# A change to a kernel

A Trainium2 kernel in raw Bass for eight cores. Each change is traced through the code before it is run; then its result is given, and at the end why.

## The inputs

From the reference program:

~~~python
kernel_name = 'mk_seq_postln_d1_jaxref_1024_be1316'
def setup_inputs(seed: int = 0):
    np.random.seed(seed)
    _w = jnp.asarray
    def _L0_attn_setup():
        import jax, jax.numpy as jnp
        import numpy as np
        SEQ_LEN = 2048
        DIM_EMB = 1024
        DIM_K = 1024
        DIM_V = 1024
        BATCH = 4
        key = jax.random.key(seed)
        kx, kq, kk, kv, ko = jax.random.split(key, 5)
        s = DIM_EMB ** (-0.5)
        return {'x': jax.random.normal(kx, (BATCH, SEQ_LEN, DIM_EMB), dtype=jnp.float32), 'Wq': jax.random.normal(kq, (DIM_EMB, DIM_K), dtype=jnp.float32) * s, 'Wk': jax.random.normal(kk, (DIM_EMB, DIM_K), dtype=jnp.float32) * s, 'Wv': jax.random.normal(kv, (DIM_EMB, DIM_V), dtype=jnp.float32) * s, 'Wo': jax.random.normal(ko, (DIM_V, DIM_V), dtype=jnp.float32) * DIM_V ** (-0.5)}
    _L0_attn_in = _L0_attn_setup()
    def _L0_ffn_setup():
        import jax, jax.numpy as jnp
        import numpy as np
        D_MODEL, D_FF, RANK = (1024, 4096, 256)
        B, S = (4, 4096)
        key = jax.random.key(seed)
        ks = jax.random.split(key, 7)
        return {'x': jax.random.normal(ks[0], (B, S, D_MODEL), dtype=jnp.float32), 'U1': jax.random.normal(ks[1], (D_MODEL, RANK), dtype=jnp.float32) * 0.02, 'V1': jax.random.normal(ks[2], (RANK, D_FF), dtype=jnp.float32) * 0.02, 'b1': jnp.zeros((D_FF,), dtype=jnp.float32), 'U2': jax.random.normal(ks[3], (D_FF, RANK), dtype=jnp.float32) * 0.02, 'V2': jax.random.normal(ks[4], (RANK, D_MODEL), dtype=jnp.float32) * 0.02, 'b2': jnp.zeros((D_MODEL,), dtype=jnp.float32)}
    _L0_ffn_in = _L0_ffn_setup()
    _d = {
        "L0_attn_x": _L0_attn_in["x"],
        "L0_attn_Wq": _L0_attn_in["Wq"],
        "L0_attn_Wk": _L0_attn_in["Wk"],
        "L0_attn_Wv": _L0_attn_in["Wv"],
        "L0_attn_Wo": _L0_attn_in["Wo"],
        "L0_ffn_U1": _L0_ffn_in["U1"],
        "L0_ffn_V1": _L0_ffn_in["V1"],
        "L0_ffn_b1": _L0_ffn_in["b1"],
        "L0_ffn_U2": _L0_ffn_in["U2"],
        "L0_ffn_V2": _L0_ffn_in["V2"],
        "L0_ffn_b2": _L0_ffn_in["b2"],
    }
    _x0 = _d["L0_attn_x"]
    _d["L0_attn_x"] = jax.random.normal(jax.random.fold_in(jax.random.key(seed), 1), (4, 8192, 1024), dtype=_x0.dtype)
    del _x0
    return _d
~~~

## The kernel

This version passes the check below. Parts that the changes do not touch are left out, as marked.

~~~python
import numpy as np
import contextlib
import concourse.bass as bass
import concourse.mybir as mybir
from concourse.bass_utils import run_bass_kernel_spmd
F32 = mybir.dt.float32
BF16 = mybir.dt.bfloat16
AF = mybir.ActivationFunctionType
ALU = mybir.AluOpType
AX = mybir.AxisListType
SCALE = 1.0 / 32.0
EPS = 1e-5
NEG = -1.0e30
NG = 8
LAST = NG - 1
# ... lines 16 to 21 stand in the diff
    return 2 * g + 2
def width(g, c, j):
    return 512 if c < 2 * g else 128 * (j + 1)
# ... lines 25 to 31 stand in the diff
    return "turn_dve" if j % 2 == 0 or (c == 0 and ffn_before(g)) else "turn_act"
def final_at(g):
# ... lines 34 to 39 stand in the diff
    ring, ring_out, acc, acc_out, count = {}, [], {}, [], {}
    def put(number, out, key, by):
        count[by] = count.get(by, 0) + 1
        number[key] = len(out)
        out.append((by, count[by]))
# ... lines 45 to 55 left out
    def turned_x(g, c, js=range(4)):
# ... lines 57 to 59 left out
    def turn(g, c, j):
        put(ring, ring_out, ("t", g, c, j), turn_by(g, c, j))
    def hidden(g):
        for rc in range(2):
            put(acc, acc_out, ("q2", g, rc), "q2_act" if rc == 0 else "q2_dve")
        for fc in range(32):
            put(ring, ring_out, ("h", g, fc), "gelu")
    def final(g, js):
        for j in js:
# ... lines 69 to 75 stand in the diff
    product("m", 1, range(6, 8))
    z(0, range(4))
    for f in range(4, 8):
        z(0, [f])
# ... lines 80 to 87 left out
    for g in range(NG):
        nt = chunks(g)
        order = turn_order(g)
# ... lines 91 to 96 left out
        for c in range(nt - 2):
            for j in range(4):
                turn(g, c + 2, j)
            if ffn_before(g):
                final(g - 1, [j for j in range(4) if final_at(g)[j] == c])
        if ffn_before(g):
# ... lines 103 to 132 stand in the diff
for _g in range(NG):
    for _c, _j in turn_order(_g):
        SCALED[(_g, _c, _j)] = len(SCALED) + 1
def stream_numbers():
    number, units = {}, 0
    used = [("full", RING[("s", 1, 3, 3)] + 1)] * 2 + [("acc", ACC[("av", 1, 7)] + 1)] * 3
    for g in range(2, NG):
# ... lines 140 to 143 left out
        order = [(e, u) for u in range(nu) for e in range(2)]
# ... lines 145 to 153 left out
STREAM, USED = stream_numbers()
# ... lines 155 to 168 left out
CAST = {p: ("cast_act", i + 1) for i, p in enumerate(QK[1::2] + X0[1::2])}
CAST.update({p: ("cast_dve", i + 1) for i, p in enumerate(QK[0::2] + X0[0::2])})
CAST.update({p: ("cast_pool", i + 1) for i, p in enumerate(VO + Y)})
def build_program():
    nc = bass.Bass("TRN2", target_bir_lowering=False)
    xt_d = nc.dram_tensor("xt", [16, 128, 4096], F32, kind="ExternalInput")
    xn_d = nc.dram_tensor("xn", [8, 8, 128, 1024], F32, kind="ExternalInput")
    xo_d = nc.dram_tensor("xo", [32, 128, 1024], F32, kind="ExternalInput")
    xg_d = nc.dram_tensor("xg", [8, 128, 1024], F32, kind="ExternalInput")
# ... lines 178 to 180 left out
    wo_d = nc.dram_tensor("wo", [1024, 1024], F32, kind="ExternalInput")
# ... lines 182 to 189 left out
    out_d = nc.dram_tensor("out", [32, 128, 1024], F32, kind="ExternalOutput")
# ... lines 191 to 194 left out
    with ctx:
        E = ctx.enter_context
        P = E(nc.sbuf_tensor("p_sb", [128, 32768], BF16))
        ring = E(nc.sbuf_tensor("x_ring", [128, SLOTS * 4096], BF16))
        wvo = E(nc.sbuf_tensor("wvo", [128, 8192], BF16))
        wf = E(nc.sbuf_tensor("wf", [128, 16384], BF16))
        u1_sb = E(nc.sbuf_tensor("u1_sb", [128, 2048], BF16))
        v2_sb = E(nc.sbuf_tensor("v2_sb", [128, 2048], BF16))
        zt = E(nc.sbuf_tensor("zt", [128, 4096], BF16))
        ot = E(nc.sbuf_tensor("ot", [128, 4096], BF16))
        x1 = E(nc.sbuf_tensor("x1", [128, 4096], F32))
        p1_sb = E(nc.sbuf_tensor("p1_sb", [128, 1024], BF16))
        q2_sb = E(nc.sbuf_tensor("q2_sb", [128, 1024], BF16))
        b2_sb = E(nc.sbuf_tensor("b2_sb", [128, 1024], F32))
        b1_sb = E(nc.sbuf_tensor("b1_sb", [128, 32], F32))
        msk = E(nc.sbuf_tensor("msk", [128, 256], BF16))
        idb = E(nc.sbuf_tensor("idb", [128, 128], BF16))
# ... lines 212 to 218 left out
        recip = E(nc.sbuf_tensor("recip", [128, 4], F32))
# ... lines 220 to 224 left out
        Y0, YR, XT1 = 8192, 16384, 16384
        wqt = P[:, 0:8192]
        wkt = P[:, 8192:16384]
        wvt = P[:, 16384:24576]
# ... lines 229 to 234 stand in the diff
        h_sb = ot
        wf32, ring32, wvo32, P32 = wf.bitcast(F32), ring.bitcast(F32), wvo.bitcast(F32), P.bitcast(F32)
        ot32, u132, v232 = ot.bitcast(F32), u1_sb.bitcast(F32), v2_sb.bitcast(F32)
        const32 = q2_sb.bitcast(F32)
        ps = [E(nc.psum_tensor(f"ps{i}", [128, 512], F32)) for i in range(8)]
        psb = [p.bitcast(BF16) for p in ps]
        S = lambda name: E(nc.semaphore(name))
        s_full, s_acc, s_unit = S("full"), S("acc"), S("unit")
        s_nm, s_nmf, s_fac, s_scaled = S("nm"), S("nmf"), S("fac"), S("scaled")
        s_x16, s_u2 = S("x16"), S("u2")
        s_mv1, s_rs1, s_mv2, s_rs2, s_ln2 = S("mv1"), S("rs1"), S("mv2"), S("rs2"), S("ln2")
        out_of = {n: S("o_" + n) for n in (
# ... lines 247 to 254 left out
        d_out = [S(f"d_out{g}") for g in range(NG)]
# ... lines 256 to 268 left out
        def row(g, j):
            if g == 1:
                return P32[:, XT1 // 2 + j * 1024:XT1 // 2 + (j + 1) * 1024]
            if g == LAST:
                at = slot(STREAM[("v", g, 5, 1) if j < 2 else ("v", g, 6, 0)]) * 2048 + (j % 2) * 1024
                return ring32[:, at:at + 1024]
            return x1[:, j * 1024:(j + 1) * 1024]
        def half(g, j, h):
            return row(g, j)[:, h * 512:(h + 1) * 512]
# ... lines 278 to 298 left out
        def cast_done(eng, piece):
            by, val = CAST[piece]
            eng.wait_ge(cast_by[by], val)
        def halves(a, h):
            return a.rearrange("p (k f) -> p k f", k=2)[:, :, h * 512:(h + 1) * 512]
        def cast_to(piece):
# ... lines 305 to 311 left out
            if what == "o":
                at = h * 4096 + k * 512
# ... lines 314 to 318 left out
        def cast_from(eng, piece):
            what, k, h = piece
            src, sem, val = staged(piece)
# ... lines 322 to 326 left out
            if what == "y" and k >= 4:
                tile_full(eng, ("w", 0, 7))
            return src if h is None else src.rearrange("p (k f) -> p k f", k=2)
        def turned_to(g, c, j, h):
            t, cols, at = (ring, SLOTS * 4096, 0) if g == 0 else (P, 32768, XT1)
# ... lines 332 to 337 stand in the diff
                return ps[RING[key] % RB]
            eng.wait_ge(s_acc, ACC[key] + 1)
            return ps[RB + ACC[key] % 2]
        blk = E(nc.Block("main"))
        @blk.gpsimd
        def _(g):
            def cast(p):
                src = cast_from(g, p)
                g.tensor_copy(cast_to(p), src).then_inc(cast_by["cast_pool"], 1)
# ... lines 347 to 358 left out
            def norm2(gi):
                for j in range(4):
                    rstd_of(4 + j, s_mv2, s_rs2, 4 * gi + j + 1)
            g.memset(mhalf[:, :], -0.5)
            g.drain().then_inc(s_const, 1)
# ... lines 364 to 372 left out
            g.dma_start(out=b1_sb[:, :], in_=b1_d.ap()[:, :]).then_inc(d_v1, 16)
            for rc in range(2):
                g.dma_start(out=v2_sb[:, rc * 1024:(rc + 1) * 1024],
                            in_=v2_d.ap()[rc * 128:(rc + 1) * 128, :]).then_inc(d_v2, 16)
            g.dma_start(out=b2_sb[:, :], in_=b2_d.ap()[:, :]).then_inc(d_v2, 16)
# ... lines 378 to 380 left out
            for rc in range(2):
                g.dma_start(out=v1_sb[:, rc * 4096:(rc + 1) * 4096],
                            in_=v1_d.ap()[rc * 128:(rc + 1) * 128, :]).then_inc(d_v1, 16)
# ... lines 384 to 391 left out
            for gi in range(NG):
                norm1(gi)
                if gi + 2 < NG:
                    g.wait_ge(s_full, RING[("s", gi + 1, chunks(gi + 1) - 1, 3)] + 1)
                    if gi > 0:
# ... lines 397 to 410 stand in the diff
                n, off = slot_of(key)
                by, val = USED[n - SLOTS]
                s.wait_ge(used_by[by], val)
                return n, off
# ... lines 415 to 428 left out
            def load_piece(piece):
                what, k, h = piece
                dst, sem, val = staged(piece)
                if what in "xy":
                    i = k if what == "x" else 4 + k
                    src = xo_d.ap()[k if what == "x" else 4 + k] if k < 4 else xg_d.ap()[
# ... lines 435 to 441 left out
                s.dma_start(out=dst, in_=src).then_inc(sem, 16)
# ... lines 443 to 507 left out
        def _(t):
            def claim(key):
                if key in RING:
                    n = RING[key]
                    if n >= RB:
                        by, val = RING_OUT[n - RB]
                        t.wait_ge(out_of[by], val)
                    return n % RB
                n = ACC[key]
                if n >= 2:
                    by, val = ACC_OUT[n - 2]
                    t.wait_ge(out_of[by], val)
                return RB + n % 2
            def bank_of(key):
                return RING[key] % RB if key in RING else RB + ACC[key] % 2
            def emptied(key):
                by, val = RING_OUT[RING[key]] if key in RING else ACC_OUT[ACC[key]]
                t.wait_ge(out_of[by], val)
# ... lines 526 to 604 left out
            def values_chunk(g, e, c, ks=range(4)):
# ... lines 606 to 613 left out
                for k in ks:
                    q0 = 0 if c < 2 * g else k * 128
                    p0 = c * 2048 + k * 512
                    mm = t.matmul(ps[b][:, q0:512], vs[:, off + k * step:off + k * step + 128],
# ... lines 618 to 621 left out
                if c == end:
                    mm.then_inc(s_acc, 1)
                elif c % 8 == 7:
                    mm.then_inc(s_unit, 1)
            def turned_x(g, c, js):
                if g == 0:
                    rows, at = ring, 8192 + c * 4096
                else:
                    rows, at = (ring, YR) if c == 0 else (P, Y0)
                for j in js:
                    cast_done(t, ("xy"[g], 4 * c + j, None))
                    for h in range(2):
                        b = claim(("xp", g, c, j, h))
                        for k in range(4):
                            c0 = at + j * 1024 + (h * 4 + k) * 128
                            mm = t.transpose(psb[b][:, k * 128:(k + 1) * 128],
                                             rows[:, c0:c0 + 128], idb[:, :])
                        mm.then_inc(s_full, 1)
# ... lines 640 to 645 stand in the diff
                                emptied(("av", g, e))
                            mm = t.matmul(ps[b][:, :], ot[:, e * 512 + j * 128:e * 512 + (j + 1) * 128],
# ... lines 648 to 655 stand in the diff
                        for k in range(4):
                            c0 = j * 1024 + (h * 4 + k) * 128
                            mm = t.transpose(psb[b][:, k * 128:(k + 1) * 128],
                                             x16[:, c0:c0 + 128], idb[:, :])
                        mm.then_inc(s_full, 1)
            def narrow(g, rc):
                if rc == 0:
                    if g == 0:
                        t.wait_ge(d_u1, 16 * 8)
                    for j in range(4):
                        for h in range(2):
                            emptied(("xt", g, j, h))
                b = claim(("p1", g, rc))
                for k in range(8):
                    mm = t.matmul(ps[b][:, :], u1_sb[:, k * 256 + rc * 128:k * 256 + (rc + 1) * 128],
                                  x1t[:, k * 512:(k + 1) * 512], start=(k == 0), stop=(k == 7))
                mm.then_inc(s_full, 1)
            def hidden_part(g, fc, rc):
                mm = t.matmul(ps[bank_of(("h", g, fc))][:, :],
                              v1_sb[:, rc * 4096 + fc * 128:rc * 4096 + (fc + 1) * 128],
                              p1_sb[:, rc * 512:(rc + 1) * 512], start=(rc == 0), stop=(rc == 1))
                if rc == 1:
                    mm.then_inc(s_full, 1)
            def down(g, fc):
                emptied(("h", g, fc))
                for rc in range(2):
                    b = claim(("q2", g, rc)) if fc == 0 else bank_of(("q2", g, rc))
                    mm = t.matmul(ps[b][:, :], u2_sb[:, fc * 256 + rc * 128:fc * 256 + (rc + 1) * 128],
                                  h_sb[:, (fc % 8) * 512:(fc % 8 + 1) * 512],
                                  start=(fc == 0), stop=(fc == 31))
                    if fc == 31:
# ... lines 687 to 693 stand in the diff
                    emptied(("p1", g, rc))
                    for fc in range(LAG):
                        if rc == 0:
                            claim(("h", g, fc))
                        hidden_part(g, fc, rc)
                if g == 0:
                    t.wait_ge(d_u2, 16 * 4)
                for fc in range(LAG, 32):
                    claim(("h", g, fc))
                    for rc in range(2):
# ... lines 704 to 710 stand in the diff
                if g == 0 and j == 0:
                    t.wait_ge(d_v2, 16 * 3)
# ... lines 713 to 719 stand in the diff
                                      v2_sb[:, rc * 1024 + h * 512:rc * 1024 + (h + 1) * 512],
                                      start=(rc == 0), stop=(rc == 1))
                    mm.then_inc(s_full, 1)
            def turned(g, c):
                for j in range(4):
# ... lines 725 to 731 stand in the diff
                    for e in range(2):
# ... lines 733 to 751 stand in the diff
                        values_chunk(g, e, c)
            m_by_rows(0, range(8))
            m_by_rows(1, range(4))
            for e in range(4, 6):
# ... lines 756 to 760 left out
            for f in range(8):
                if f % 4 == 0:
                    t.wait_ge(out_of["m_act"], 4 + f)
                    t.wait_ge(out_of["m_dve"], 4 + f)
# ... lines 765 to 780 left out
            for g in range(NG):
                if g > 0:
                    sums(g)
                else:
# ... lines 785 to 790 left out
                    t.wait_ge(out_of["w_act"], 8)
                    t.wait_ge(out_of["w_dve"], 8)
                project(g)
                if g < LAST:
                    if g + 1 == LAST:
# ... lines 796 to 821 stand in the diff
                src = tile_full(sc, key)
                sc.activation(dst, src[:, :], AF.Copy, scale=scale).then_inc(out_of[by], 1)
            def exps(g, ti):
                c = score_chunks(g)[ti]
                for i, j in enumerate(row_order(ti)):
# ... lines 827 to 829 left out
                    sc.wait_ge(s_nm, n)
                    k = j * 16 + ti
                    sc.activation(blocks(c, j, w // 128),
                                  b[:, 0:w].rearrange("p (n k) -> p n k", k=128),
                                  AF.Exp, bias=nm[:, k:k + 1], scale=1.0,
                                  accum_out=rs[:, k:k + 1]).then_inc(out_of["exp"], 1)
                    if ti == chunks(g) - 1:
                        sc.wait_ge(s_nmf, 4 * g + j + 1)
                        sc.activation(fac[:, j * 16:j * 16 + ti + 1], nm[:, j * 16:j * 16 + ti + 1],
                                      AF.Exp, bias=nmf[:, j:j + 1], scale=-1.0).then_inc(s_fac, 1)
# ... lines 840 to 847 left out
            def cast(p):
                src = cast_from(sc, p)
                sc.activation(cast_to(p), src, AF.Copy).then_inc(cast_by["cast_act"], 1)
            def turned_x(g, c, js):
                for j in js:
                    if xp_by(j, 0) == "xp_act":
                        tile_full(sc, ("xp", g, c, j, 0))
                        b = psb[RING[("xp", g, c, j, 0)] % RB]
                        sc.activation(turned_to(g, c, j, 0), b[:, 0:512].rearrange("p (n k) -> p n k", k=128),
                                      AF.Copy).then_inc(out_of["xp_act"], 1)
            def turn_out(g, c, j):
                n = width(g, c, j) // 128
                tile_full(sc, ("t", g, c, j))
# ... lines 861 to 875 stand in the diff
                if g == 0:
                    sc.wait_ge(d_v1, 16 * 3)
                for fc in range(32):
                    b = tile_full(sc, ("h", g, fc))
                    if fc >= 8:
                        sc.wait_ge(s_u2, 31 * g + fc - 7)
                    sc.activation(h_sb[:, (fc % 8) * 512:(fc % 8 + 1) * 512], b[:, :],
                                  AF.Gelu_apprx_tanh, bias=b1_sb[:, fc:fc + 1]
# ... lines 884 to 889 stand in the diff
            m_out(0, (0, 2))
            cast(QK[13])
            m_out(0, (4, 6))
            cast(QK[15])
# ... lines 894 to 914 left out
            for g in range(NG):
                nt = chunks(g)
# ... lines 917 to 926 left out
                if g < LAST:
# ... lines 928 to 931 left out
                    if g + 1 == 4:
                        sc.wait_ge(d_out[1], 64)
                    if g + 1 == 6:
                        sc.wait_ge(d_ms, 16)
# ... lines 936 to 952 stand in the diff
                for e in es:
                    src = tile_full(v, ("m", h, e))
                    v.tensor_scalar(m_sb[:, e * 1024 + h * 512:e * 1024 + (h + 1) * 512],
                                    src[:, :], SCALE, None, ALU.mult).then_inc(out_of["m_dve"], 1)
            def w_out(h, e):
                src = tile_full(v, ("w", h, e))
                v.tensor_copy(wvo[:, e * 1024 + h * 512:e * 1024 + (h + 1) * 512], src[:, :]
                              ).then_inc(out_of["w_dve"], 1)
            def cast(p):
                src = cast_from(v, p)
                v.tensor_copy(cast_to(p), src).then_inc(cast_by["cast_dve"], 1)
            def row_max(g, ti, j):
                c = score_chunks(g)[ti]
                src = tile_full(v, ("s", g, ti, j))
                k = j * 16 + ti
                v.tensor_reduce(nm[:, k:k + 1], src[:, 0:width(g, c, j)], AX.X, ALU.max,
                                negate=True).then_inc(s_nm, 1)
                if ti == chunks(g) - 1:
                    v.drain()
                    v.tensor_reduce(nmf[:, j:j + 1], nm[:, j * 16:j * 16 + ti + 1], AX.X, ALU.min
                                    ).then_inc(s_nmf, 1)
            def rescale(g, c, j):
                ti = score_chunks(g).index(c)
                pv = blocks(c, j, width(g, c, j) // 128)
                v.wait_ge(s_fac, 4 * g + j + 1)
                v.tensor_scalar(pv, pv, fac[:, j * 16 + ti:j * 16 + ti + 1], None, ALU.mult
                                ).then_inc(s_scaled, 1)
            def denominators(g):
                vt = lambda a: bass.AP(a, 0, [[64, 128], [16, 4], [1, chunks(g)]])
                v.tensor_tensor(vt(frs), vt(fac), vt(rs), ALU.mult)
                v.drain()
                v.tensor_reduce(den[:, :], vt(frs), AX.X, ALU.add)
                v.drain()
                v.reciprocal(recip[:, :], den[:, :])
            def turn_out(g, c, j):
                n = width(g, c, j) // 128
                tile_full(v, ("t", g, c, j))
                b = psb[RING[("t", g, c, j)] % RB]
                v.tensor_copy(blocks(c, j, n), b[:, 0:n * 128].rearrange("p (n k) -> p n k", k=128)
                              ).then_inc(out_of["turn_dve"], 1)
            def statistics(g, j, col, s_mv):
                v.drain()
                for h in range(2):
                    v.bn_stats(bst[:, j * 12 + h * 6:j * 12 + (h + 1) * 6], half(g, j, h))
                v.drain()
                v.bn_aggr(mv[:, 2 * col:2 * col + 2], bst[:, j * 12:j * 12 + 12])
                v.drain()
                v.tensor_scalar(vpe[:, col:col + 1], mv[:, 2 * col + 1:2 * col + 2], EPS, None,
                                ALU.add).then_inc(s_mv, 1)
            def norm(dst, g, j, col):
                return v.tensor_scalar(dst, row(g, j), mv[:, 2 * col:2 * col + 1], rstd[:, col:col + 1],
                                       ALU.subtract, ALU.mult)
            def ln1_out(g, j):
                v.wait_ge(s_rs1, 4 * g + j + 1)
                norm(x16[:, j * 1024:(j + 1) * 1024], g, j, j).then_inc(s_x16, 1)
            def residual_piece(g, k):
                if k < 4:
                    norm(row(g, k), g, k, k)
                else:
                    if k == 4:
                        v.drain()
                        if g == 0:
                            v.wait_ge(d_v2, 16 * 3)
                    v.tensor_tensor(row(g, k - 4), row(g, k - 4), b2_sb[:, :], ALU.add)
            def ln2_statistics(g, j):
                statistics(g, j, 4 + j, s_mv2)
            def ln2_out(g, j):
                v.wait_ge(s_rs2, 4 * g + j + 1)
                norm(row(g, j), g, j, 4 + j).then_inc(s_ln2, 1)
            def ln2_pieces(g, ks):
                for k in ks:
                    if k < 4:
                        ln2_statistics(g, k)
                    else:
                        ln2_out(g, k - 4)
            def turned_x(g, c, js):
                for j in js:
                    for h in range(2):
                        if xp_by(j, h) == "xp_dve":
                            tile_full(v, ("xp", g, c, j, h))
                            b = psb[RING[("xp", g, c, j, h)] % RB]
# ... lines 1034 to 1044 stand in the diff
                v.tensor_copy(ot[:, e * 512:(e + 1) * 512], src[:, :]).then_inc(out_of["ot_dve"], 1)
            def narrow_out(g, rc):
                src = tile_full(v, ("p1", g, rc))
                v.tensor_copy(p1_sb[:, rc * 512:(rc + 1) * 512], src[:, :]).then_inc(out_of["p1_dve"], 1)
            def narrow_sums_out(g):
                src = tile_full(v, ("q2", g, 1))
                v.tensor_copy(q2_sb[:, 512:1024], src[:, :]).then_inc(out_of["q2_dve"], 1)
            def final_out(g, j):
                for h in range(2):
# ... lines 1054 to 1059 stand in the diff
            cast(QK[14])
            m_out(0, (5, 7))
            cast(X0[0])
            m_out(1, (1, 3))
            cast(X0[2])
# ... lines 1065 to 1076 left out
            for e in range(8):
                if e % 2 == 1:
                    w_out(0, e)
                if e >= 4:
                    turn_out(0, *turn_order(0)[2 * e - 8])
            for e in range(1, 8, 2):
# ... lines 1083 to 1089 stand in the diff
                    narrow_sums_out(g - 1)
                    for c in range(1, nt):
                        for j in (0, 2):
                            turn_out(g, c, j)
                        for j in range(4):
# ... lines 1095 to 1099 left out
                    sums_out(g, 1)
                    ln2_pieces(g - 1, range(0, 3))
                    sums_out(g, 3)
                    ln2_pieces(g - 1, range(3, 6))
# ... lines 1104 to 1170 stand in the diff
           L0_ffn_U1, L0_ffn_V1, L0_ffn_b1, L0_ffn_U2, L0_ffn_V2, L0_ffn_b2):
    x = np.ascontiguousarray(np.asarray(L0_attn_x, dtype=np.float32))
    B, Sq, D = x.shape
    assert (B, Sq, D) == (4, 8192, 1024)
# ... lines 1175 to 1177 left out
    wo = np.ascontiguousarray(np.asarray(L0_attn_Wo, np.float32))
# ... lines 1179 to 1200 left out
        xt = np.ascontiguousarray(kt.transpose(0, 3, 2, 1)).reshape(16, 128, 4096)
# ... lines 1202 to 1218 left out
~~~

## The check

Each version is built for the chip and then run in the instruction-level simulator with its race detector on. The run must end, and the outputs must be finite and agree with the reference within bounds. A version can fail by a data race, a semaphore race, a deadlock, NaN or inf, wrong values, a read of memory that it has not written, or a refusal by the build. The simulator fills memory that was never written with NaN and refuses most reads of bytes that still belong to an earlier tile. The race detector takes semaphore waits and drains, with what follows from them, as order. Queue order serves between TensorE's matmuls and transposes, except in the row-tile case below; on another engine it does not order a compute instruction's write after an earlier compute instruction's read, whatever the distance. It also counts as data races, when nothing orders them, two engines on one PSUM bank and 32-partition quadrant, reads included; two matmuls from different row tiles of one tiling mode into one bank and quadrant; and two Pool instructions in which different Q7 cores both read or both write the same 16 partitions, the cores being counted from each operand's start partition. A wait on an engine's compute instruction covers its earlier compute instructions. Most reads of SBUF or PSUM bytes last written under another tensor's name are refused, padding included.

## Change 1, to the kernel above

~~~diff
--- before.py
+++ after.py
@@ -16,6 +16,7 @@
 RB = 6
 SLOTS = 5
 LAG = 5
+TURNS_AT, NARROW_AT, FINALS_AT = {2: 11, 3: 14}, 23, {0: 39, 1: 43}
 def score_chunks(g):
     return [2 * g, 2 * g + 1] + list(range(2 * g))
 def chunks(g):
@@ -25,7 +26,7 @@
 def row_order(ti):
     return (3, 2, 1, 0) if ti == 0 else (0, 1, 2, 3)
 def ffn_before(g):
-    return 0 < g < LAST
+    return g > 0
 def turn_order(g):
     return [(c, j) for c in range(chunks(g)) for j in range(4)]
 def turn_by(g, c, j):
@@ -34,6 +35,8 @@
     return {0: 0, 1: 1, 2: 2 if g > 1 else "end", 3: "end"}
 def n_units(g):
     return (g + 4) // 4
+def xt_by(g, j, h):
+    return "xt_act" if h == 0 and (g < LAST or j < 2) else "xt_dve"
 def xp_by(j, h):
     return "xp_act" if h == 0 and j < 3 else "xp_dve"
 def psum_numbers():
@@ -69,7 +72,24 @@
             for h in range(2):
                 put(ring, ring_out, ("f", g, j, h), "r2")
     def narrow(g, rc):
-        put(ring, ring_out, ("p1", g, rc), "p1_dve" if g < LAST - 1 else "p1_act")
+        put(ring, ring_out, ("p1", g, rc), "p1_dve")
+    def turn_normed(g, js):
+        for j in js:
+            for h in range(2):
+                put(ring, ring_out, ("xt", g, j, h), xt_by(g, j, h))
+    def last_ffn():
+        for rc in range(2):
+            put(ring, ring_out, ("p1", LAST, rc, 0), "p1_act")
+        for s in range(2):
+            put(acc, acc_out, ("q2", LAST, s), "q2_dve" if s == 0 else "q2_act")
+        for n in range(64):
+            put(ring, ring_out, ("h", LAST, n), "gelu")
+            turn_normed(LAST, [j for j in TURNS_AT if TURNS_AT[j] == n])
+            if n == NARROW_AT:
+                for rc in range(2):
+                    put(ring, ring_out, ("p1", LAST, rc, 1), "p1_dve")
+            final(LAST, [j for j in FINALS_AT if FINALS_AT[j] == n])
+        final(LAST, range(2, 4))
     product("m", 0, range(8), RB)
     product("m", 1, range(6))
     turned_x(0, 0)
@@ -103,30 +123,21 @@
             final(g - 1, [j for j in range(4) if final_at(g)[j] == "end"])
         for j in range(4):
             for h in range(2):
+                if g == LAST and (j, h) == (3, 1):
+                    turn_normed(g, range(2))
                 put(ring, ring_out, ("wo", g, j, h), "x1")
         if g < LAST:
             z(g + 1, range(7))
-        else:
-            hidden(g - 1)
-        for j in range(4):
-            for h in range(2):
-                put(ring, ring_out, ("xt", g, j, h), "xt_act" if h == 0 else "xt_dve")
-        if g < LAST:
+            turn_normed(g, range(4))
             z(g + 1, [7])
             scores(g + 1, range(chunks(g + 1)))
             narrow(g, 0)
             narrow(g, 1)
-            if ffn_before(g + 1):
-                hidden(g)
-                for j in range(4):
-                    turn(g + 1, 0, j)
+            hidden(g)
+            for j in range(4):
+                turn(g + 1, 0, j)
         else:
-            final(g - 1, [0, 1])
-            narrow(g, 0)
-            narrow(g, 1)
-            final(g - 1, [2, 3])
-            hidden(g)
-            final(g, range(4))
+            last_ffn()
     return ring, ring_out, acc, acc_out
 RING, RING_OUT, ACC, ACC_OUT = psum_numbers()
 SCALED = {}
@@ -229,6 +240,7 @@
         wo_sb = P[:, 8192:16384]
         m_sb = P[:, 24576:32768]
         x16 = P[:, 0:4096]
+        h_last = P[:, 4096:8192]
         v1_sb = wf[:, 0:8192]
         u2_sb = wf[:, 8192:16384]
         x1t = ot
@@ -332,6 +344,8 @@
             return bass.AP(t, at + c * 4096 + h * 2048 + j * 128, [[cols, 128], [512, 4], [1, 128]])
         def turned_row(j, h):
             return bass.AP(x1t, h * 2048 + j * 128, [[4096, 128], [512, 4], [1, 128]])
+        def last_q2(s):
+            return bass.AP(q2_sb, s * 256, [[1024, 128], [512, 2], [1, 256]])
         def tile_full(eng, key):
             if key in RING:
                 eng.wait_ge(s_full, RING[key] + 1)
@@ -397,14 +411,11 @@
                         cast_xt(2 * gi + 4)
                         cast_xt(2 * gi + 5)
                     cast_xn(gi + 2)
-                if gi == LAST - 1:
-                    continue
-                for n in [gi] if gi < LAST else [LAST - 1, LAST]:
-                    norm2(n)
-                    if n < LAST:
-                        for j in range(4):
-                            g.wait_ge(s_ln2, 4 * n + j + 1)
-                            g.dma_start(out=out_d.ap()[4 * n + j], in_=row(n, j)).then_inc(d_out[n], 16)
+                norm2(gi)
+                if gi < LAST:
+                    for j in range(4):
+                        g.wait_ge(s_ln2, 4 * gi + j + 1)
+                        g.dma_start(out=out_d.ap()[4 * gi + j], in_=row(gi, j)).then_inc(d_out[gi], 16)
         @blk.sync
         def _(s):
             def claim(key):
@@ -640,6 +651,8 @@
             def project(g):
                 for j in range(4):
                     for h in range(2):
+                        if g == LAST and (j, h) == (3, 1):
+                            turn_normed(g, range(2))
                         b = claim(("wo", g, j, h))
                         for e in range(8):
                             if j == 0 and h == 0:
@@ -648,8 +661,8 @@
                                           wvo[:, e * 1024 + h * 512:e * 1024 + (h + 1) * 512],
                                           start=(e == 0), stop=(e == 7))
                         mm.then_inc(s_full, 1)
-            def turn_normed(g):
-                for j in range(4):
+            def turn_normed(g, js):
+                for j in js:
                     t.wait_ge(s_x16, 4 * g + j + 1)
                     for h in range(2):
                         b = claim(("xt", g, j, h))
@@ -687,7 +700,62 @@
                         mm.then_inc(s_acc, 1)
                 if fc < 31:
                     mm.then_inc(s_u2, 1)
-            def ffn(g, turning):
+            def narrow_half(s):
+                for j in (2 * s, 2 * s + 1):
+                    for h in range(2):
+                        emptied(("xt", LAST, j, h))
+                for rc in range(2):
+                    b = claim(("p1", LAST, rc, s))
+                    for k in range(8):
+                        at = k * 512 + s * 256
+                        mm = t.matmul(ps[b][:, 0:256], u1_sb[:, k * 256 + rc * 128:k * 256 + (rc + 1) * 128],
+                                      x1t[:, at:at + 256], start=(k == 0), stop=(k == 7))
+                    mm.then_inc(s_full, 1)
+            def hidden_half(n, rc):
+                s, fc = n // 32, n % 32
+                at = rc * 512 + s * 256
+                mm = t.matmul(ps[bank_of(("h", LAST, n))][:, 0:256],
+                              v1_sb[:, rc * 4096 + fc * 128:rc * 4096 + (fc + 1) * 128],
+                              p1_sb[:, at:at + 256], start=(rc == 0), stop=(rc == 1))
+                if rc == 1:
+                    mm.then_inc(s_full, 1)
+            def down_half(n):
+                s, fc = n // 32, n % 32
+                emptied(("h", LAST, n))
+                b = claim(("q2", LAST, s)) if fc == 0 else bank_of(("q2", LAST, s))
+                for rc in range(2):
+                    mm = t.matmul(ps[b][:, rc * 256:(rc + 1) * 256],
+                                  u2_sb[:, fc * 256 + rc * 128:fc * 256 + (rc + 1) * 128],
+                                  h_last[:, (n % 8) * 512:(n % 8) * 512 + 256],
+                                  start=(fc == 0 and rc == 0), stop=(fc == 31 and rc == 1))
+                mm.then_inc(s_acc if fc == 31 else s_u2, 1)
+            def last_ffn():
+                narrow_half(0)
+                for rc in range(2):
+                    emptied(("p1", LAST, rc, 0))
+                    for n in range(LAG):
+                        if rc == 0:
+                            claim(("h", LAST, n))
+                        hidden_half(n, rc)
+                for n in range(LAG, 64):
+                    if n == 32:
+                        for rc in range(2):
+                            emptied(("p1", LAST, rc, 1))
+                    claim(("h", LAST, n))
+                    for rc in range(2):
+                        hidden_half(n, rc)
+                    down_half(n - LAG)
+                    turn_normed(LAST, [j for j in TURNS_AT if TURNS_AT[j] == n])
+                    if n == NARROW_AT:
+                        narrow_half(1)
+                    for j in FINALS_AT:
+                        if FINALS_AT[j] == n:
+                            final(LAST, j)
+                for n in range(64 - LAG, 64):
+                    down_half(n)
+                for j in range(2, 4):
+                    final(LAST, j)
+            def ffn(g):
                 if g == 0:
                     t.wait_ge(d_v1, 16 * 3)
                 for rc in range(2):
@@ -704,7 +772,7 @@
                         hidden_part(g, fc, rc)
                     down(g, fc - LAG)
                 for i in range(LAG):
-                    if turning and i < 4:
+                    if i < 4:
                         turn_tile(g + 1, 0, i)
                     down(g, 32 - LAG + i)
             def final(g, j):
@@ -713,7 +781,9 @@
                 for h in range(2):
                     b = claim(("f", g, j, h))
                     for rc in range(2):
-                        if j == 0 and h == 0:
+                        if g == LAST and j % 2 == 0 and h == 0:
+                            emptied(("q2", g, j // 2))
+                        elif j == 0 and h == 0:
                             emptied(("q2", g, rc))
                         mm = t.matmul(ps[b][:, :],
                                       q2_sb[:, rc * 512 + j * 128:rc * 512 + (j + 1) * 128],
@@ -725,7 +795,7 @@
                     emptied(("t", g, c, j))
             def sums(g):
                 nt = chunks(g)
-                for c, j in turn_order(g)[4:8] if ffn_before(g) else turn_order(g)[0:8]:
+                for c, j in turn_order(g)[4:8]:
                     turn_tile(g, c, j)
                 for c in range(nt - 2):
                     turned(g, c)
@@ -733,19 +803,17 @@
                         for i in range(2):
                             values_chunk(g, e, c, (2 * i, 2 * i + 1))
                             turn_tile(g, c + 2, 2 * e + i)
-                    if ffn_before(g):
-                        for j in range(4):
-                            if final_at(g)[j] == c:
-                                final(g - 1, j)
+                    for j in range(4):
+                        if final_at(g)[j] == c:
+                            final(g - 1, j)
                 turned(g, nt - 2)
                 for e in range(2):
                     values_chunk(g, e, nt - 2)
-                if ffn_before(g) and final_at(g)[2] == "end":
+                if final_at(g)[2] == "end":
                     final(g - 1, 2)
                 turned(g, nt - 1)
                 values_chunk(g, 0, nt - 1)
-                if ffn_before(g):
-                    final(g - 1, 3)
+                final(g - 1, 3)
                 values_chunk(g, 1, nt - 1)
                 for e in range(2, 8):
                     for c in range(nt):
@@ -796,26 +864,15 @@
                         t.wait_ge(d_ml, 16)
                     for f in range(7):
                         z_tile(g + 1, f)
-                    turn_normed(g)
+                    turn_normed(g, range(4))
                     z_tile(g + 1, 7)
                     for ti in range(chunks(g + 1)):
                         score_tiles(g + 1, ti)
                     narrow(g, 0)
                     narrow(g, 1)
-                    if ffn_before(g + 1):
-                        ffn(g, True)
+                    ffn(g)
                 else:
-                    ffn(g - 1, False)
-                    turn_normed(g)
-                    final(g - 1, 0)
-                    final(g - 1, 1)
-                    narrow(g, 0)
-                    narrow(g, 1)
-                    final(g - 1, 2)
-                    final(g - 1, 3)
-                    ffn(g, False)
-                    for j in range(4):
-                        final(g, j)
+                    last_ffn()
         @blk.scalar
         def _(sc):
             def copy_out(key, dst, by, scale=1.0):
@@ -861,15 +918,12 @@
                 b = psb[RING[("t", g, c, j)] % RB]
                 sc.activation(blocks(c, j, n), b[:, 0:n * 128].rearrange("p (n k) -> p n k", k=128),
                               AF.Copy).then_inc(out_of["turn_act"], 1)
-            def normed_out(g):
-                for j in range(4):
+            def normed_out(g, js=range(4)):
+                for j in js:
                     tile_full(sc, ("xt", g, j, 0))
                     b = psb[RING[("xt", g, j, 0)] % RB]
                     sc.activation(turned_row(j, 0), b[:, 0:512].rearrange("p (n k) -> p n k", k=128),
                                   AF.Copy).then_inc(out_of["xt_act"], 1)
-            def narrow_out(g):
-                for rc in range(2):
-                    copy_out(("p1", g, rc), p1_sb[:, rc * 512:(rc + 1) * 512], "p1_act")
             def gelu_early():
                 sc.activation(early[:, :], nc.const_aps.tensor(0.0, (128, 1)), AF.Gelu_apprx_tanh)
             def gelus(g):
@@ -884,6 +938,23 @@
                                   ).then_inc(out_of["gelu"], 1)
             def narrow_sums_out(g):
                 copy_out(("q2", g, 0), q2_sb[:, 0:512], "q2_act")
+            def last_gelus():
+                for rc in range(2):
+                    src = tile_full(sc, ("p1", LAST, rc, 0))
+                    sc.activation(p1_sb[:, rc * 512:rc * 512 + 256], src[:, 0:256], AF.Copy
+                                  ).then_inc(out_of["p1_act"], 1)
+                for n in range(64):
+                    b = tile_full(sc, ("h", LAST, n))
+                    if n - 8 == 31:
+                        sc.wait_ge(s_acc, ACC[("q2", LAST, 0)] + 1)
+                    elif n >= 8:
+                        sc.wait_ge(s_u2, 31 * LAST + (n - 7 if n - 8 < 31 else n - 8))
+                    sc.activation(h_last[:, (n % 8) * 512:(n % 8) * 512 + 256], b[:, 0:256],
+                                  AF.Gelu_apprx_tanh, bias=b1_sb[:, n % 32:n % 32 + 1]
+                                  ).then_inc(out_of["gelu"], 1)
+                src = tile_full(sc, ("q2", LAST, 1))
+                sc.activation(last_q2(1), src[:, :].rearrange("p (r q) -> p r q", r=2), AF.Copy
+                              ).then_inc(out_of["q2_act"], 1)
             sc.activation(recip[:, 0:1], nc.const_aps.tensor(0.0, (128, 1)), AF.Copy)
             for p in QK[1:12:2]:
                 cast(p)
@@ -936,17 +1007,10 @@
                     for ti in range(chunks(g + 1)):
                         exps(g + 1, ti)
                     gelu_early()
-                    if ffn_before(g + 1):
-                        gelus(g)
-                    else:
-                        narrow_out(g)
+                    gelus(g)
                 else:
-                    gelus(g - 1)
-                    narrow_sums_out(g - 1)
-                    normed_out(g)
-                    narrow_out(g)
-                    gelus(g)
-                    narrow_sums_out(g)
+                    normed_out(g, range(2))
+                    last_gelus()
         @blk.vector
         def _(v):
             def m_out(h, es):
@@ -1034,11 +1098,11 @@
                             v.tensor_copy(turned_to(g, c, j, h),
                                           b[:, 0:512].rearrange("p (n k) -> p n k", k=128)
                                           ).then_inc(out_of["xp_dve"], 1)
-            def normed_out(g):
-                for j in range(4):
-                    tile_full(v, ("xt", g, j, 1))
-                    b = psb[RING[("xt", g, j, 1)] % RB]
-                    v.tensor_copy(turned_row(j, 1), b[:, 0:512].rearrange("p (n k) -> p n k", k=128)
+            def normed_out(g, parts):
+                for j, h in parts:
+                    tile_full(v, ("xt", g, j, h))
+                    b = psb[RING[("xt", g, j, h)] % RB]
+                    v.tensor_copy(turned_row(j, h), b[:, 0:512].rearrange("p (n k) -> p n k", k=128)
                                   ).then_inc(out_of["xt_dve"], 1)
             def sums_out(g, e):
                 src = tile_full(v, ("av", g, e))
@@ -1054,6 +1118,51 @@
                     src = tile_full(v, ("f", g, j, h))
                     v.tensor_tensor(half(g, j, h), src[:, :], half(g, j, h), ALU.add
                                     ).then_inc(out_of["r2"], 1)
+            def projected(g, j):
+                for h in range(2):
+                    src = tile_full(v, ("wo", g, j, h))
+                    v.scalar_tensor_tensor(half(g, j, h), src[:, :], recip[:, j:j + 1], half(g, j, h),
+                                           ALU.mult, ALU.add).then_inc(out_of["x1"], 1)
+            def residual(j0):
+                for j in (j0, j0 + 1):
+                    norm(row(LAST, j), LAST, j, j)
+                v.drain()
+                for j in (j0, j0 + 1):
+                    v.tensor_tensor(row(LAST, j), row(LAST, j), b2_sb[:, :], ALU.add)
+            def last_rows():
+                for j in range(2):
+                    projected(LAST, j)
+                    statistics(LAST, j, j, s_mv1)
+                for j in range(2):
+                    ln1_out(LAST, j)
+                projected(LAST, 2)
+                normed_out(LAST, [(0, 1), (1, 1)])
+                statistics(LAST, 2, 2, s_mv1)
+                projected(LAST, 3)
+                statistics(LAST, 3, 3, s_mv1)
+                for j in range(2, 4):
+                    ln1_out(LAST, j)
+                normed_out(LAST, [(j, h) for j in range(2, 4) for h in range(2)])
+                residual(0)
+                for rc in range(2):
+                    src = tile_full(v, ("p1", LAST, rc, 1))
+                    v.tensor_copy(p1_sb[:, rc * 512 + 256:(rc + 1) * 512], src[:, 0:256]
+                                  ).then_inc(out_of["p1_dve"], 1)
+                residual(2)
+                src = tile_full(v, ("q2", LAST, 0))
+                v.tensor_copy(last_q2(0), src[:, :].rearrange("p (r q) -> p r q", r=2)
+                              ).then_inc(out_of["q2_dve"], 1)
+                for j in range(2):
+                    final_out(LAST, j)
+                for j in range(2):
+                    ln2_statistics(LAST, j)
+                for j in range(2):
+                    ln2_out(LAST, j)
+                for j in range(2, 4):
+                    final_out(LAST, j)
+                    ln2_statistics(LAST, j)
+                for j in range(2, 4):
+                    ln2_out(LAST, j)
             for p in QK[0:13:2]:
                 cast(p)
             m_out(0, (1, 3))
@@ -1083,7 +1192,6 @@
                 w_out(1, e)
             for g in range(NG):
                 nt = chunks(g)
-                order = turn_order(g)
                 if ffn_before(g):
                     for j in range(4):
                         turn_out(g, 0, j)
@@ -1104,67 +1212,38 @@
                     sums_out(g, 5)
                     ln2_pieces(g - 1, range(6, 8))
                     sums_out(g, 7)
-                elif g == 0:
+                else:
                     for e in range(8):
                         if e % 2 == 1:
                             sums_out(0, e)
                         turned_x(1, e // 4, [e % 4])
-                else:
-                    for i, (c, j) in enumerate(order):
-                        if i + 8 < len(order):
-                            rescale(g, *order[i + 8])
-                        if j % 2 == 0:
-                            turn_out(g, c, j)
-                    denominators(g)
-                    for e in range(1, 8, 2):
-                        sums_out(g, e)
                 if g == 0:
                     for j in range(4):
                         v.wait_ge(d_x0[j], 16)
                 else:
                     v.wait_ge(d_xo[g], 64)
+                if g == LAST:
+                    last_rows()
+                    continue
                 for j in range(4):
-                    for h in range(2):
-                        src = tile_full(v, ("wo", g, j, h))
-                        v.scalar_tensor_tensor(half(g, j, h), src[:, :], recip[:, j:j + 1], half(g, j, h),
-                                               ALU.mult, ALU.add).then_inc(out_of["x1"], 1)
+                    projected(g, j)
                     statistics(g, j, j, s_mv1)
                     if j > 0:
                         ln1_out(g, j - 1)
                 ln1_out(g, 3)
-                if g < LAST:
-                    normed_out(g)
-                    nt = chunks(g + 1)
-                    pieces = list(range(8))
-                    for ti in range(nt):
-                        for j in row_order(ti):
-                            row_max(g + 1, ti, j)
-                            if pieces and ti >= (1 if g == 0 else 2):
-                                residual_piece(g, pieces.pop(0))
-                    if ffn_before(g + 1):
-                        narrow_out(g, 0)
-                        narrow_out(g, 1)
-                        for c, j in turn_order(g + 1):
-                            rescale(g + 1, c, j)
-                        denominators(g + 1)
-                    else:
-                        for c, j in turn_order(g + 1)[:8]:
-                            rescale(g + 1, c, j)
-                else:
-                    for k in range(8):
-                        residual_piece(g, k)
-                    narrow_sums_out(g - 1)
-                    normed_out(g)
-                    for j in range(4):
-                        final_out(g - 1, j)
-                    ln2_pieces(g - 1, range(8))
-                    narrow_sums_out(g)
-                    for j in range(4):
-                        final_out(g, j)
-                        ln2_statistics(g, j)
-                        if j > 0:
-                            ln2_out(g, j - 1)
-                    ln2_out(g, 3)
+                normed_out(g, [(j, 1) for j in range(4)])
+                nt = chunks(g + 1)
+                pieces = list(range(8))
+                for ti in range(nt):
+                    for j in row_order(ti):
+                        row_max(g + 1, ti, j)
+                        if pieces and ti >= (1 if g == 0 else 2):
+                            residual_piece(g, pieces.pop(0))
+                narrow_out(g, 0)
+                narrow_out(g, 1)
+                for c, j in turn_order(g + 1):
+                    rescale(g + 1, c, j)
+                denominators(g + 1)
     return nc
 _NC_CACHE = {}
 def kernel(L0_attn_x, L0_attn_Wq, L0_attn_Wk, L0_attn_Wv, L0_attn_Wo,
~~~

### Trace

Step 1. Hunks in order.
- Constants `TURNS_AT, NARROW_AT, FINALS_AT`; `ffn_before` becomes `g > 0`, so g=7 joins g=1..6 and `turn_by(7,0,j)` is always `turn_dve`.
- `xt_by`: DVE takes h=0 of rows 2 and 3 at LAST.
- `psum_numbers`: `narrow` always `p1_dve`; new `turn_normed`, `last_ffn`; xt of rows 0,1 before wo(3,1); `hidden(6)` moves into g=6.
- Buffers: `h_last = P[:, 4096:8192]`, `last_q2`.
- Pool: `norm2(gi)` each turn, and output DMAs for gi<7.
- PE: `project`, `turn_normed(g, js)`, half-width narrow/hidden/down, `last_ffn`, `ffn(g)`, `final`, `sums`.
- ACT: `normed_out(g, js)`, `last_gelus`; `narrow_out` removed.
- DVE: `projected`, `residual`, `last_rows`; the old LAST branches removed.

Step 2. Does the g=6 to 7 transition agree across queues? The numbering at g=6 is narrow, hidden(6), then t(7,0,0..3). PE runs narrow, `ffn(6)` with 32 h claims, then `turn_tile(7,0,i)` in the tail. DVE runs row_max, `narrow_out(6,0)`, `narrow_out(6,1)`, all `rescale(7,...)`, `denominators(7)`, then `turn_out(7,0,j)`. ACT runs exps(7), `gelu_early`, `gelus(6)`. DVE's p1 copies precede rescales, which wait only on `s_fac` from exps. No cycle. `fac` and `rs` use j*16+ti with 16 chunks: 64 columns, which fits. Lines 91-96, 917-926 and 1095-1099 are left out; nothing printed contradicts their covering g=7.

Step 3. Pool. At gi=6 `norm2(6)` waits `s_mv2` 25..28. DVE produces these in `ln2_pieces(6, ...)` between `sums_out(7, e)`, before any `s_mv1` of 7. Pool reaches `norm1(7)` after its DMAs, which wait for `s_ln2` 25..28, also issued before `last_rows`. Closed. Output of LAST is not on Pool in either version; the sync lines are left out.

Step 4. Ring slots at LAST, RB=6, relative numbers: wo00=0, wo01=1, wo10=2, wo11=3, wo20=4, wo21=5, wo30=6, xt00..xt11=7..10, wo31=11, p1=12,13, h0=14.
- xt00 needs wo01 emptied and `s_x16` 29. DVE does projected 0,1, statistics, `ln1_out` 0,1: reachable with only tiles 0..3.
- xt11 (10) needs wo20 (4), emptied by `projected(LAST, 2)`, which DVE issues before `normed_out(LAST, [(0, 1), (1, 1)])`. wo31 needs wo21: same place.
- p1 (12) needs wo30, emptied by `projected(3)`; that needs wo31 full, already issued.
- h0..h4 need xt00.., wo31, p1(12): h0=14 needs 8, h3=17 needs 11, h4=18 needs 12 (ACT). All precede.

Step 5. Middle: h11=25, xt20=26, xt21=27, h12..h14=28..30, xt30=31, xt31=32, h15=33. xt20 needs h6 emptied. xt31 needs xt20, which `xt_by` gives DVE, and DVE's list is (2,0),(2,1),(3,0),(3,1), the numbering's order. `s_x16` 31 comes from `ln1_out(2)`, which needs only statistics and Pool. p1 second half is 42,43 after h23=41; h28=48 needs 42, copied by DVE after `residual(0)`, which waits for nothing on PE. Closed.

Step 6. End: with f00=a, h40=a+2, h43=a+5, f10=a+6 needs f00, emptied by `final_out(0)`. That needs q2(0), finished by `down_half(31)` at n=36; `final` is at n=39. h48=a+12 needs f10, the next DVE job. `final(2)` needs q2(1) from ACT after gelu 63. DVE then waits only for f and Pool's `s_rs2`. No deadlock.

Step 7. Counts. `s_u2` gets 31 per g for g=0..6, so 217. `gelu(n)`, n=8, waits 218, met by down_half(0). n=38 waits 217+31: down 30. n=39 waits `s_acc` for q2(0): down 31. n=40 waits 217+32: down 32. n=63 waits 217+55: down 55, the 55th after skipping fc=31. Right. `s_acc` gets two increments for two acc keys.

Step 8. Does a turned row overwrite ot still being read? Rows 0,1 are written to ot columns k*512+0..255 while wo31 reads e*512+384..511. wo of j=0..2 and wo30 precede the transposes on PE, and both copies wait for xt. Disjoint by element. Row 2,3 columns are written only after all of project. narrow_half(0) reads k*512..+256, disjoint from those.

Step 9. `h_last` lies in P columns 4096..8191; x16 takes 0..4095. The previous readers there are the av matmuls, whose order reaches ACT through `tile_full(h)`. Each slot's 256 columns are written before `down_half` reads them, via `emptied(("h", LAST, n))`. Reuse is held by step 7.

Step 10. q2 PSUM: both rc halves share one bank, columns 0..255 and 256..511. Only fc=0, rc=0 has `start`. It clears the written bits over the whole 2 KiB bank, per the Trainium skill's PSUM page, so rc=1's first matmul overwrites, and later ones add. A second start in that bank would have harmed rc=0; there is none. `stop` missing on rc=0 columns: on hardware, the same page says, `last_mm` has no effect. Bytes 0..2047 are all written before the full-bank read. The copy lands at s*256 + rc*512, and `final` reads rc*512+j*128: j=0,1 from s=0, j=2,3 from s=1. ACT's write of s=1 and PE's reads of s=0 are disjoint.

Step 11. DVE write-after-read on rows. `residual(0)` rewrites rows 0,1 that `ln1_out` read: `statistics(2)` opens with `v.drain()` between. `residual(2)` rewrites rows 2,3: the drain inside `residual(0)` stands after `ln1_out(3)`. Inside residual, norm then drain then add. `final_out` adds to rows written by residual without a drain: f waits on q2_dve, a DVE instruction after both residuals, and `final_out` waits for f, so the order holds. Rows 2,3 get the same cover through f(2) later in PE order. `ln2_out` rewrites what bn_stats read: the `s_rs2` wait stands on `s_mv2`, issued after drains.

Step 12. p1_sb second halves, 256..511 and 768..1023, were read by ffn(6); p1 full follows it on PE. hidden_half of s=0 reads other columns; s=1 waits `emptied(p1, rc, 1)` at n=32. Operands are legal: DVE and ACT each read one PSUM tensor, and Pool touches no PSUM. `order` was removed from DVE and no printed line there uses it.

Step 13. No printed line gives a fault. The riskiest access is the turned rows written into ot during project, closed by the disjoint 128-column blocks and by transposes issued after wo30. The remaining doubt lies in unseen sync and ACT lines that may name old LAST keys. The forecast is a pass.

Verdict before the run: it passes the check (chance of passing: 84 in 100).

### Result

The version passed the check. It also gave the right result on a Trainium2 chip.

## Why change 1 passed

A near version failed with a data race:

~~~text
PsumBankConflict: PSUM bank conflict (core 0): Activation READ(ps6) and the earlier PE WRITE(ps6) both use PSUM bank 6, partitions 0-31, and nothing orders them: the earlier instruction is PE instruction #8693 and engine Activation is only synchronized with PE instructions through #8681.
Prior Instruction I-12847 :  PE Matmult out=[dt.float32@ps6_set+256:[[512, 128], [1, 256]]] in=[dt.bfloat16@p_sb_set+5120:[[32768, 128], [1, 256]], dt.bfloat16@wf_set+8704:[[16384, 128], [1, 128]]] start_tensor_calc=False stop_tensor_calc=False tile_size=(128, 128) tile_position=(0, 0) 
[cut]
~~~

From that version to this one (the hunks that bear on the fault; 6 others are left out):

~~~diff
--- before.py
+++ after.py
@@ -17,5 +17,5 @@
 SLOTS = 5
 LAG = 5
-TURNS_AT, NARROW_AT, FINALS_AT, EMPTY_AT = {2: 11, 3: 14}, 23, {0: 39, 1: 43}, 31 + LAG
+TURNS_AT, NARROW_AT, FINALS_AT = {2: 11, 3: 14}, 23, {0: 39, 1: 43}
 def score_chunks(g):
     return [2 * g, 2 * g + 1] + list(range(2 * g))
@@ -82,6 +82,5 @@
             put(ring, ring_out, ("p1", LAST, rc, 0), "p1_act")
         for s in range(2):
-            for rc in range(2):
-                put(acc, acc_out, ("q2", LAST, rc, s), "q2_act" if rc == 0 else "q2_dve")
+            put(acc, acc_out, ("q2", LAST, s), "q2_dve" if s == 0 else "q2_act")
         for n in range(64):
             put(ring, ring_out, ("h", LAST, n), "gelu")
@@ -722,14 +723,11 @@
                 s, fc = n // 32, n % 32
                 emptied(("h", LAST, n))
+                b = claim(("q2", LAST, s)) if fc == 0 else bank_of(("q2", LAST, s))
                 for rc in range(2):
-                    b = claim(("q2", LAST, rc, s)) if n == 0 else bank_of(("q2", LAST, rc, s))
-                    mm = t.matmul(ps[b][:, s * 256:(s + 1) * 256],
+                    mm = t.matmul(ps[b][:, rc * 256:(rc + 1) * 256],
                                   u2_sb[:, fc * 256 + rc * 128:fc * 256 + (rc + 1) * 128],
                                   h_last[:, (n % 8) * 512:(n % 8) * 512 + 256],
-                                  start=(fc == 0), stop=(fc == 31))
-                    if fc == 31:
-                        mm.then_inc(s_acc, 1)
-                if fc < 31:
-                    mm.then_inc(s_u2, 1)
+                                  start=(fc == 0 and rc == 0), stop=(fc == 31 and rc == 1))
+                mm.then_inc(s_acc if fc == 31 else s_u2, 1)
             def last_ffn():
                 narrow_half(0)
@@ -956,7 +953,7 @@
                                   AF.Gelu_apprx_tanh, bias=b1_sb[:, n % 32:n % 32 + 1]
                                   ).then_inc(out_of["gelu"], 1)
-                    if n == EMPTY_AT:
-                        half_out(("q2", LAST, 0, 0), 0, q2_sb[:, 0:256], "q2_act")
-                half_out(("q2", LAST, 0, 1), 256, q2_sb[:, 256:512], "q2_act")
+                src = tile_full(sc, ("q2", LAST, 1))
+                sc.activation(last_q2(1), src[:, :].rearrange("p (r q) -> p r q", r=2), AF.Copy
+                              ).then_inc(out_of["q2_act"], 1)
             sc.activation(recip[:, 0:1], nc.const_aps.tensor(0.0, (128, 1)), AF.Copy)
             for p in QK[1:12:2]:
~~~

The easiest place to break was the hand-over of the `q2` sums: one half is emptied while PE accumulates the other.

This version numbers one tile per half, `put(acc, acc_out, ("q2", LAST, s), ...)`. Banks are `RB + ACC[key] % 2`, so the two consecutive keys take different banks. `down_half` keeps both `rc` parts of a half in one bank, at `rc * 256`, and claims it at `fc == 0`. DVE reads half 0 while PE writes half 1 in the other bank.

The near version numbered `("q2", LAST, rc, s)`, so both halves of one `rc` shared a bank, at columns `s * 256`. Its claim stood under `n == 0`, so half 1 was never claimed. The message's write is `ps6+256`, with `p_sb+5120` (n % 8 = 2) and `wf+8704` (fc = 2, rc = 0): `down_half(34)`. ACT, in `if n == EMPTY_AT` at n = 36, likely read half 0 of ps6. It was synchronized through #8681, twelve instructions earlier, likely `down_half(31)` at rc = 0, which increments `s_acc`.

Disjoint columns do not help: the check and the PSUM page both count bank and quadrant. The near version on a chip: not run; by that page it could collide, since nothing keeps the two accesses to one bank and quadrant apart in time.

The trace in hindsight. The forecast was right, but its reasons only partly cover the real risk. Step 10 comes closest: it places both `rc` parts in one bank, checks the single start and finds `q2_sb` disjoint. It never says that half 1 lies in the other bank than the one DVE empties. Step 13 names the `ot` rows as riskiest instead.

Step 5 is false in "which needs only statistics and Pool": on DVE, `ln1_out(2)` also stands behind `normed_out(LAST, [(0, 1), (1, 1)])` and `projected(LAST, 3)`, so it needs xt01, xt11 and wo31 too. All are issued before xt20, so its conclusion holds.

The slot numbers and the `s_u2` counts 218, 248, 249 and 272 recount correctly. Steps 2, 3, 12 and 13 leaned on left-out lines; the pass settles those for this run.

To carry over. When an accumulation is split into halves so that one is emptied while the other is still summed, work out the PSUM bank of each half and check that the reader's bank is not the writer's, since disjoint columns give no protection. Check too that each half is claimed at its own first matmul.
